# A change to a kernel

A Trainium2 kernel in raw Bass for eight cores. Each change is traced through the code before it is run; then its result is given, and at the end why.

## The inputs

From the reference program:

~~~python
kernel_name = 'mk_seq_postln_d1_jaxref_2048_8fdde7'
def setup_inputs(seed: int = 0):
    np.random.seed(seed)
    _w = jnp.asarray
    def _L0_attn_setup():
        import jax, jax.numpy as jnp
        import numpy as np
        import math
        H = 16
        DN = 128
        DR = 64
        DV = 128
        ROPE_BASE = 10000.0
        def _rope_cos_sin(seq_len, dim, dtype):
            inv_freq = 1.0 / ROPE_BASE ** (jnp.arange(0, dim, 2, dtype=jnp.float32) / dim)
            t = jnp.arange(seq_len, dtype=jnp.float32)
            freqs = t[:, None] * inv_freq[None, :]
            return (jnp.cos(freqs).astype(dtype), jnp.sin(freqs).astype(dtype))
        def _apply_rope(x, cos, sin):
            half = x.shape[-1] // 2
            x1, x2 = (x[..., :half], x[..., half:])
            c = cos[None, :, None, :]
            s = sin[None, :, None, :]
            return jnp.concatenate([x1 * c - x2 * s, x1 * s + x2 * c], axis=-1)
        key = jax.random.key(seed)
        ks = jax.random.split(key, 5)
        hidden = 2048
        B, S = (1, 2048)
        q_size = H * (DN + DR)
        v_size = H * DV
        std = 0.02
        return {'hidden_states': jax.random.normal(ks[0], (B, S, hidden), jnp.float32), 'Wq': jax.random.normal(ks[1], (q_size, hidden), jnp.float32) * std, 'Wk': jax.random.normal(ks[2], (q_size, hidden), jnp.float32) * std, 'Wv': jax.random.normal(ks[3], (v_size, hidden), jnp.float32) * std, 'Wo': jax.random.normal(ks[4], (hidden, v_size), jnp.float32) * std}
    _L0_attn_in = _L0_attn_setup()
    def _L0_ffn_setup():
        import jax, jax.numpy as jnp
        import numpy as np
        EPS = 1e-08
        def _quantize(w):
            gamma = jnp.mean(jnp.abs(w))
            return jnp.clip(jnp.round(w / (gamma + EPS)), -1.0, 1.0)
        def _bitlinear(x, w):
            return jnp.matmul(x, _quantize(w).T)
        key = jax.random.key(seed)
        k1, k2, k3, k4 = jax.random.split(key, 4)
        d, h = (2048, 5632)
        x = jax.random.normal(k1, (4, 2048, d), dtype=jnp.float32)
        w1 = jax.random.normal(k2, (h, d), dtype=jnp.float32)
        w2 = jax.random.normal(k3, (h, d), dtype=jnp.float32)
        w3 = jax.random.normal(k4, (d, h), dtype=jnp.float32)
        return {'x': x, 'w1': w1, 'w2': w2, 'w3': w3}
    _L0_ffn_in = _L0_ffn_setup()
    _d = {
        "L0_attn_hidden_states": _L0_attn_in["hidden_states"],
        "L0_attn_Wq": _L0_attn_in["Wq"],
        "L0_attn_Wk": _L0_attn_in["Wk"],
        "L0_attn_Wv": _L0_attn_in["Wv"],
        "L0_attn_Wo": _L0_attn_in["Wo"],
        "L0_ffn_w1": _L0_ffn_in["w1"],
        "L0_ffn_w2": _L0_ffn_in["w2"],
        "L0_ffn_w3": _L0_ffn_in["w3"],
    }
    _x0 = _d["L0_attn_hidden_states"]
    _d["L0_attn_hidden_states"] = jax.random.normal(jax.random.fold_in(jax.random.key(seed), 1), (2, 8192, 2048), dtype=_x0.dtype)
    del _x0
    return _d
~~~

## The kernel

This version passes the check below. Parts that the changes do not touch are left out, as marked.

~~~python
import math
from contextlib import ExitStack
import numpy as np
import concourse.bass as bass
import concourse.mybir as mybir
from concourse.bass_utils import run_bass_kernel_spmd
F32 = mybir.dt.float32
BF16 = mybir.dt.bfloat16
AF = mybir.ActivationFunctionType
ALU = mybir.AluOpType
AX = mybir.AxisListType
NCORE = 8
B, S, D = 2, 8192, 2048
H, DN, DR = 16, 128, 64
QK = H * (DN + DR)
FH = 5632
TOK = 2048
SC_NOPE = 1.0 / math.sqrt(128.0)
EPS_LN = 1e-5
GAMMA_EPS = 1e-8
W_NELEM = float(FH * D)
BASE = 16512
OUT_TOK = True
def rope_perm():
    perm = list(range(2048))
    for g in range(4):
        for i in range(4):
            perm += [2048 + (4 * g + i) * 64 + r for r in range(32)]
    for g in range(4):
        for i in range(4):
            perm += [2048 + (4 * g + i) * 64 + 32 + r for r in range(32)]
    return np.asarray(perm)
def rope_tables():
    inv_freq = (np.float32(1.0) / (np.float32(10000.0) ** (
        np.arange(0, DR, 2, dtype=np.float32) / np.float32(DR)))).astype(np.float32)
    t = np.arange(S, dtype=np.float32)
    freqs = t[:, None] * inv_freq[None, :]
    cos = np.cos(freqs).astype(np.float32)
    sin = np.sin(freqs).astype(np.float32)
    c2 = np.ascontiguousarray(np.tile(cos.T, (4, 1)))
    s2 = np.ascontiguousarray(np.tile(sin.T, (4, 1)))
    return c2, s2
class Mem:
    def __init__(self, nc):
        self.nc = nc
        self.top = BASE
        self.small()
        self.stage0 = self.top
        self.proj()
        self.top = self.stage0
        self.attn()
        self.top = self.stage0
        self.oproj()
        self.ffn()
    def put(self, name, cols, dtype, rows=128):
        size = cols * (4 if dtype == F32 else 2)
        off = (self.top + 31) // 32 * 32
        assert off + size <= 229344, (name, off, size)
        self.top = off + size
        return self.nc.alloc_sbuf_tensor_at(name, [rows, cols], dtype, offset=off)[:, :]
    def at(self, name, off, cols, dtype, rows=128):
        return self.nc.alloc_sbuf_tensor_at(name, [rows, cols], dtype, offset=off)[:, :]
# ... lines 63 to 115 left out
        assert self.top <= self.attn_off, self.top
        self.attn_o = self.at("attn_o", self.attn_off, 32768, BF16)
    def oproj(self):
        self.wo = self.put("wo", 32768, BF16)
        self.y = [self.put(f"y{i}", 2048, F32) for i in range(2)]
        self.x1s = [self.put(f"x1s{i}", 2048, BF16) for i in range(2)]
        assert self.top <= self.stage0 + 32 + 90112
    def ffn(self):
        self.x1t = self.at("x1t", self.attn_off, 32768, BF16)
        self.yb = [self.at(f"yb{i}", self.attn_off + 8192 * i, 2048, F32) for i in range(8)]
        self.top = self.stage0
        self.h = self.put("h_sb", 45056, BF16)
        self.top = (self.top + 63) // 32 * 32
        w0 = self.top
        self.wf = [self.put(f"wf{i}", 2048, F32) for i in range(3)]
        w1 = self.top
        self.sgA = self.put("sgA", 2048, BF16)
        self.sgB = self.put("sgB", 2048, BF16)
        self.wq = [self.put(f"wq{i}", 2048, BF16) for i in range(4)]
        w2 = self.top
        self.sig = [self.put(f"sig{i}", 512, F32) for i in range(2)]
        self.xr = [self.at(f"xr{i}", w1 + 22528 + 1024 * i, 512, BF16) for i in range(2)]
        assert self.top <= self.attn_off, self.top
        self.w3 = [self.at("w3_0", w0, 11264, BF16), self.at("w3_1", w1, 11264, BF16)]
        assert w0 + 22528 <= w1 and w1 + 24576 <= w2
        self.yst = [self.at(f"yst{i}", w2 + 2048 * i, 512, F32) for i in range(2)]
SEMS = (
    ["init"]
    + [f"x_in{i}" for i in range(4)] + [f"w_in{i}" for i in range(24)] + ["tab_in0", "tab_in1"]
    + [f"start{i}" for i in range(4)]
    + ["pe_chain", "act_evac", "dve_evac", "dve_rope", "sq_rope", "norm_mm", "norm_max", "norm_row", "norm_red"]
    + [f"k_out{i}" for i in range(6)] + [f"v_out{i}" for i in range(8)]
    + ["gt_in0", "gt_in1", "gamma_red", "gamma_acc", "gamma_pe", "gamma_act", "gamma_dve", "mh_dve", "mh_act"]
    + ["mh_pe", "mh_bc", "kq_in0", "kq_in1", "v_in0", "v_in1", "s_ready", "s_read", "l_acc", "l_join", "av_mm",
       "l_col", "l_inv", "l_row", "l_bc", "o_evac"]
    + ["eye_in", "wo_in", "xo_in0", "xo_in1", "o_mm", "y3", "y3_bn", "y3_mv", "y3_ln", "y3_rs", "x1_norm", "x1_out0", "x1_out1", "xt_mm",
       "xt_ev"]
    + ["wf_in0", "wf_in1", "wf_in2", "sgn_act", "quant", "w3_sign", "w3_quant", "w3_out", "up_mm", "sig_act", "h_out", "w3_in0", "w3_in1", "xr_in0",
       "xr_in1", "dn_mm", "y4", "y4_out0", "y4_out1"] + [f"yb_in{i}" for i in range(8)]
    + ["y5", "y5_bn", "y5_mv", "y5_ln", "y5_rs", "y5_norm"] + [f"fin{i}" for i in range(8)]
)
GAMMA = [(i, name, r) for i, name in enumerate(("w1t", "w2t", "w3t")) for r in range(44)]
NG = len(GAMMA)
UNITS = [(1, quad, c) for quad in range(5) for c in range(4)] \
    + [(0, quad, c) for quad in range(5) for c in range(4)] \
    + [(0, quad, c) for c in range(4, 12) for quad in range(5)] \
    + [(0, quad, c) for quad in range(5) for c in range(12, 16)]
NNORM = len(UNITS)
VCHUNKS = list(range(12, 16)) + list(range(12))
GAMMA_UNIT0 = 6
def unit_tiles(quad):
    return (16, 20, 17, 21, 18, 22, 19, 23) if quad == 4 else tuple(range(4 * quad, 4 * quad + 4))
class ProjCount:
    def __init__(self):
        self.first, self.unit, self.evac = [], [], []
        self.act_after, self.pairs_after = [], []
        self.x_end, self.w_end = {}, {}
        act = pairs = 0
        for u, (q, quad, c) in enumerate(UNITS):
            self.first.append(len(self.unit))
            for j, tl in enumerate(unit_tiles(quad)):
                self.unit.append(u)
                if quad == 4:
                    pairs += j % 2
                    self.evac.append(("dve_evac", pairs if j % 2 else pairs + 1))
                else:
                    act += 1
                    self.evac.append(("act_evac", act))
                self.x_end[c] = self.w_end[(0 if q else 24) + tl] = len(self.unit)
            self.act_after.append(act)
            self.pairs_after.append(pairs)
        self.n_qk, self.act_qk = len(self.unit), act
        for i, c in enumerate(VCHUNKS):
            for _ in range(16):
                act += 1
                self.evac.append(("act_evac", act))
            self.x_end[c if c >= 12 else 16 + c] = self.n_qk + 16 * (i + 1)
        self.n = len(self.evac)
        self.act = act
P = ProjCount()
ROPE_UNITS = [u for u, (_, quad, _) in enumerate(UNITS) if quad == 4]
GAMMA_OF = {u: i for i, u in enumerate([u for u, (_, quad, _) in enumerate(UNITS) if quad < 4 and u >= GAMMA_UNIT0])}
GAMMA_V0 = len(GAMMA_OF)
def pe_proj(pe, m, s, pp):
    def norm(u):
        _, quad, _ = UNITS[u]
        b = 3072 + 512 * (u % 2)
        if quad == 4:
            pe.wait_ge(s["sq_rope"], P.pairs_after[u])
        else:
            pe.wait_ge(s["act_evac"], P.act_after[u])
        if u >= 2:
            pe.wait_ge(s["norm_max"], u - 1)
        for j in range(4):
            ps = pp[32 * j:32 * j + 32, b:b + 512]
            if quad == 4:
                ch = P.first[u] + 2 * j
                pe.matmul(ps, m.ones_bf, m.sqs[ch % 8], start=True, stop=False)
                mm = pe.matmul(ps, m.ones_bf, m.sqs[(ch + 1) % 8], start=False, stop=True)
            else:
                mm = pe.matmul(ps, m.ones_bf, m.sqs[(P.first[u] + j) % 8], start=True, stop=True)
        mm.then_inc(s["norm_mm"], 1)
    for f in range(16):
        if f % 4 == 0:
            pe.wait_ge(s[f"start{f // 4}"], 80)
        for tl in range(4):
            mm = pe.matmul(pp[:, 512 * tl:512 * tl + 512], m.w[:, tl * 2048 + f * 128:tl * 2048 + f * 128 + 128],
                           m.x[0][:, f * 512:(f + 1) * 512], start=(f == 0), stop=(f == 15))
            if f == 15:
                mm.then_inc(s["pe_chain"], 1)
    for u, (q, quad, c) in enumerate(UNITS):
        if u == 0:
            continue
        x = m.x[c % 4]
        if quad == 0 and (q or c >= 4):
            pe.wait_ge(s[f"x_in{c % 4}"], 16 * (c // 4 + (1 if c % 4 else 0)))
        for j, tl in enumerate(unit_tiles(quad)):
            ch = P.first[u] + j
            if c == 0:
                pe.wait_ge(s[f"w_in{tl}"], (16 if q else 32) - (16 if tl < 4 else 0))
            if ch >= 6:
                name, value = P.evac[ch - 6]
# ... lines 238 to 242 left out
            mm.then_inc(s["pe_chain"], 1)
            if j == 1 and u:
                norm(u - 1)
    for i, c in enumerate(VCHUNKS):
        x = m.x[c % 4]
        if c < 12:
            pe.wait_ge(s[f"x_in{c % 4}"], 16 * (c // 4 + (5 if c % 4 else 4)))
        for dvc in range(4):
            if i == 0:
                pe.wait_ge(s[f"w_in{4 * dvc}"], 48 if dvc else 32)
            for tb in range(4):
                ch = P.n_qk + 16 * i + 4 * dvc + tb
# ... lines 255 to 261 left out
                mm.then_inc(s["pe_chain"], 1)
            if i == 0 and dvc == 0:
                norm(NNORM - 1)
            if i == 15 and dvc == 0:
                pe.wait_ge(s["gamma_acc"], 3)
                pe.wait_ge(s["norm_max"], NNORM)
                pe.matmul(pp[0:1, 3072:3076], m.ones_f[:, 0:1], m.gacc, start=True, stop=True).then_inc(s["gamma_pe"], 1)
            if i == 15 and dvc == 1:
                pe.wait_ge(s["gamma_dve"], 1)
                pe.matmul(pp[:, 3584:3587], m.ones_row, m.grow[0:1, 0:3], start=True, stop=True).then_inc(
# ... lines 272 to 274 left out
NQB = 64
SUM_AT = 6
KQ_DMAS = 10
def tile_slot(QB, t):
    return QB * 32 + t + (QB - (1 if t < SUM_AT else 0) if QB else 0)
def sum_slot(QB):
    return tile_slot(QB + 1, SUM_AT) - 1 if QB + 1 < NQB else tile_slot(QB, 31) + 1
def pe_attn(pe, m, s, pp):
    pe.wait_ge(s["act_evac"], P.act)
# ... lines 284 to 299 left out
    def row_sum(QB):
        sl = sum_slot(QB)
        b = 1024 * (sl % 3)
        pe.wait_ge(s["s_read"], sl - 2)
        pe.wait_ge(s["l_join"], QB + 1)
        for j in range(4):
            for half in range(2):
                q = 512 * half + 128 * j
                mm = pe.matmul(pp[32 * j:32 * j + 32, b:b + 128], m.ones_f, m.lacc[QB % 2][:, q:q + 128],
                               start=(half == 0), stop=(half == 1))
        mm.then_inc(s["s_ready"], 1)
    for QB in range(NQB):
# ... lines 312 to 316 left out
        for t in range(0, 32, 2):
            if QB and t == SUM_AT:
                row_sum(QB - 1)
            for x in range(2):
# ... lines 321 to 346 left out
def pe_oproj(pe, m, s, pp):
    for tb in range(16):
        pe.wait_ge(s["o_evac"], 61 + tb // 4)
        for j in range(4):
            c = tb * 4 + j
            if tb == 0:
                pe.wait_ge(s["s_read"], sum_slot(NQB - 1) + 1)
                pe.wait_ge(s["wo_in"], 256)
            else:
                pe.wait_ge(s["y3"], c - 3)
            for h in range(16):
                mm = pe.matmul(pp[:, 512 * j:512 * j + 512], m.attn_o[:, h * 2048 + tb * 128:h * 2048 + tb * 128 + 128],
                               m.wo[:, h * 2048 + j * 512:h * 2048 + j * 512 + 512], start=(h == 0), stop=(h == 15))
            mm.then_inc(s["o_mm"], 1)
            if j == 2 and tb:
                pe_turn(pe, m, s, pp, tb - 1)
def pe_turn(pe, m, s, pp, tb):
    pe.wait_ge(s["x1_norm"], tb + 1)
    if tb == 0:
        pe.wait_ge(s["eye_in"], 16)
        pe.wait_ge(s["o_evac"], 64)
    for j in range(4):
        if tb:
            pe.wait_ge(s["xt_ev"], 4 * tb + j - 3)
        for i in range(4):
            k = 4 * j + i
            mm = pe.matmul(pp[:, 2048 + 512 * j + 128 * i:2048 + 512 * j + 128 * i + 128],
                           m.x1s[tb % 2][:, k * 128:(k + 1) * 128], m.eye, start=True, stop=True)
        mm.then_inc(s["xt_mm"], 1)
def pe_ffn(pe, m, s, pp):
    for fh in range(2):
        for o in range(22):
            go = fh * 22 + o
            for tc in range(4):
                u = 4 * go + tc
                b = 1024 * (u % 4)
                if u >= 4:
                    pe.wait_ge(s["h_out"], u - 3)
                else:
                    pe.wait_ge(s["xt_ev"], (16, 32, 62, 64)[tc])
                    pe.wait_ge(s["y3"], 64)
                if fh == 1 and o == 0:
                    pe.wait_ge(s["y4"], 64)
                for x in range(2):
                    if tc == 0:
                        pe.wait_ge(s["quant"], 2 * go + x + 1)
                    wq = m.wq[(2 * go + x) % 4]
                    for f in range(16):
                        mm = pe.matmul(pp[:, b + 512 * x:b + 512 * x + 512], wq[:, f * 128:(f + 1) * 128],
                                       m.x1t[:, f * 2048 + tc * 512:f * 2048 + tc * 512 + 512],
                                       start=(f == 0), stop=(f == 15))
                mm.then_inc(s["up_mm"], 1)
                if u == 0:
                    pe_turn(pe, m, s, pp, 15)
        pe.wait_ge(s["h_out"], 88 * (fh + 1))
        if fh == 0:
            for j in range(4):
                pe.wait_ge(s[f"w3_in{j % 2}"], 16 * (j // 2 + 1))
                for tb in range(16):
                    c = j * 16 + tb
                    if c >= 8:
                        pe.wait_ge(s["y4"], c - 7)
                    pe_down(pe, m, s, pp, c, tb, m.w3[j % 2])
        else:
            for hf in range(2):
                for j in range(4):
                    p = hf * 4 + j
                    pe.wait_ge(s[f"w3_in{p % 2}"], 16 * (p // 2 + 3))
                    for i in range(8):
                        c = p * 8 + i
                        if c >= 8:
                            pe.wait_ge(s["y5"], c - 7)
                        pe_down(pe, m, s, pp, c, hf * 8 + i, m.w3[p % 2])
def pe_down(pe, m, s, pp, c, tb, w3):
    b = 512 * (c % 8)
    for f in range(22):
        mm = pe.matmul(pp[:, b:b + 512], m.h[:, f * 2048 + tb * 128:f * 2048 + tb * 128 + 128],
                       w3[:, f * 512:(f + 1) * 512], start=(f == 0), stop=(f == 21))
    mm.then_inc(s["dn_mm"], 1)
def act_proj(act, m, s, pp):
    for u, (q, quad, c) in enumerate(UNITS):
        if quad == 4:
            continue
        for j in range(4):
            ch = P.first[u] + j
            ps = pp[:, 512 * (ch % 6):512 * (ch % 6) + 512]
            act.wait_ge(s["pe_chain"], ch + 1)
            if ch >= 6:
                act.wait_ge(s[f"k_out{ch % 6}"], 16 * (ch // 6))
                if P.evac[ch - 6][0] == "dve_evac":
                    act.wait_ge(s["sq_rope"], P.evac[ch - 6][1])
            if q:
                act.mul(out=m.kst[ch % 6], in_=ps, mul=SC_NOPE)
            else:
                act.copy(out=m.kst[ch % 6], in_=ps)
            if ch >= 8:
                act.wait_ge(s["norm_mm"], P.unit[ch - 8] + 1)
            act.activation(out=m.sqs[ch % 8], in_=ps, func=AF.Square, scale=SC_NOPE if q else 1.0).then_inc(
                s["act_evac"], 1)
    for i in range(16):
        v = m.vst[i % 2].rearrange("p (h k d) -> p h k d", h=16, k=4)
        for dvc in range(4):
            if i >= 2:
                act.wait_ge(s[f"v_out{4 * (i % 2) + dvc}"], 16 * (i // 2))
            for tb in range(4):
                ch = P.n_qk + 16 * i + 4 * dvc + tb
                act.wait_ge(s["pe_chain"], ch + 1)
                act.copy(out=v[:, 4 * dvc:4 * dvc + 4, tb, :],
                         in_=pp[:, 512 * (ch % 6):512 * (ch % 6) + 512].rearrange("p (h d) -> p h d", h=4)).then_inc(
                    s["act_evac"], 1)
            if i == 15 and dvc == 0:
                act.wait_ge(s["gamma_pe"], 1)
                act.copy(out=m.grow, in_=pp[0:1, 3072:3076]).then_inc(s["gamma_act"], 1)
            if i == 15 and dvc == 1:
                act.wait_ge(s["gamma_pe"], 2)
                act.copy(out=m.thr, in_=pp[:, 3584:3587]).then_inc(s["gamma_act"], 1)
# ... lines 463 to 470 left out
def act_attn(act, m, s, pp):
    act.wait_ge(s["mh_bc"], 1)
    def row_sum(QB):
        sl = sum_slot(QB)
        act.wait_ge(s["s_ready"], sl + 1)
        if QB:
            act.wait_ge(s["l_col"], 16 * QB)
        act.copy(out=m.lrow, in_=pp[:, 1024 * (sl % 3):1024 * (sl % 3) + 128]).then_inc(s["s_read"], 1)
    for QB in range(NQB):
        h = QB // 4
        for t in range(32):
            if QB and t == SUM_AT:
                row_sum(QB - 1)
            g = QB * 32 + t
# ... lines 485 to 494 left out
    def turn(tb):
        for j in range(4):
            act.wait_ge(s["xt_mm"], 4 * tb + j + 1)
            act.copy(out=m.x1t.rearrange("p (k n) -> p k n", k=16)[:, 4 * j:4 * j + 4, tb * 128:(tb + 1) * 128],
                     in_=pp[:, 2048 + 512 * j:2560 + 512 * j].rearrange("p (k n) -> p k n", k=4)).then_inc(
                s["xt_ev"], 1)
    for tb in range(16):
# ... lines 502 to 510 left out
def act_rstd(act, m, s, y, tb):
    act.wait_ge(s[y + "_mv"], tb + 1)
    if tb >= 2:
        act.wait_ge(s["x1_norm" if y == "y3" else "y5_norm"], tb - 1)
    elif y == "y5":
        act.wait_ge(s["x1_norm"], 16)
    act.activation(out=m.lnv[tb % 2], in_=m.mv[tb % 2][:, 1:2], func=AF.Ln, bias=m.eps).then_inc(s[y + "_ln"], 1)
    act.wait_ge(s[y + "_ln"], tb + 1)
    act.activation(out=m.rstd[tb % 2], in_=m.lnv[tb % 2], func=AF.Exp, scale=-0.5).then_inc(s[y + "_rs"], 1)
def act_sign(act, m, s, n):
    x, o = n % 2, n // 2
    act.wait_ge(s[f"wf_in{x}"], 16 * (o + 1))
    if n:
        act.wait_ge(s["quant"], n)
    if x == 0 and o:
        act.wait_ge(s["w3_out"], 16 * o)
    act.sign(out=m.sgA, in_=m.wf[x], bias=m.negthr[:, x:x + 1])
    act.sign(out=m.sgB, in_=m.wf[x], bias=m.thr[:, x:x + 1]).then_inc(s["sgn_act"], 1)
def act_sign3(act, m, s, o):
    act.wait_ge(s["wf_in2"], 16 * (o + 1))
    act.wait_ge(s["quant"], 2 * (o + 1))
    act.sign(out=m.sgA, in_=m.wf[2], bias=m.negthr[:, 2:3])
    act.sign(out=m.sgB, in_=m.wf[2], bias=m.thr[:, 2:3]).then_inc(s["w3_sign"], 1)
def act_ffn(act, m, s, pp):
    for fh in range(2):
        for o in range(22):
            go = fh * 22 + o
            for tc in range(4):
                u = 4 * go + tc
                act.wait_ge(s["up_mm"], u + 1)
                if u >= 2:
                    act.wait_ge(s["h_out"], u - 1)
                if fh == 1 and o == 0 and tc < 2:
                    act.wait_ge(s[f"y4_out{tc}"], 16 * 32)
                act.activation(out=m.sig[u % 2], in_=pp[:, 1024 * (u % 4):1024 * (u % 4) + 512], func=AF.Sigmoid,
                               scale=0.5).then_inc(s["sig_act"], 1)
                if tc < 2 and o < 21:
                    act_sign(act, m, s, 2 * (go + 1) + tc)
                if tc == 2 and o < 21:
                    act_sign3(act, m, s, go + 1)
        if fh == 0:
            act.wait_ge(s["dn_mm"], 64)
            act_sign(act, m, s, 44)
            act_sign(act, m, s, 45)
            act_sign3(act, m, s, 22)
    for tb in range(16):
        act_rstd(act, m, s, "y5", tb)
def dve_proj(dve, m, s, pp):
    def norm_max(u):
        q, quad, c = UNITS[u]
        col = quad * 4 + c if q else 20 + quad * 16 + c
        dve.wait_ge(s["norm_mm"], u + 1)
        dve.tensor_reduce(out=m.nmx[:, col:col + 1], in_=pp[:, 3072 + 512 * (u % 2):3584 + 512 * (u % 2)], axis=AX.X,
                          op=ALU.max).then_inc(s["norm_max"], 1)
    def gamma(gi):
        dve.wait_ge(s[f"gt_in{gi % 2}"], 16 * (gi // 2 + 1))
        dve.tensor_reduce(out=m.gpart[:, gi:gi + 1], in_=m.gt[gi % 2], axis=AX.X, op=ALU.add,
                          apply_absolute_value=True).then_inc(s["gamma_red"], 1)
    def rope(u, n_unit):
        for i in range(4):
# ... lines 571 to 598 left out
            dve.tensor_tensor(out=q2, in0=k2, in1=k2, op=ALU.mult).then_inc(s["sq_rope"], 1)
    for u, (q, quad, c) in enumerate(UNITS):
        if quad == 4:
            rope(u, ROPE_UNITS.index(u))
        if u:
            norm_max(u - 1)
        if u in GAMMA_OF:
            gamma(GAMMA_OF[u])
    norm_max(NNORM - 1)
    for n in range(NG - GAMMA_V0):
# ... lines 609 to 622 left out
    dve.tensor_scalar(out=m.negthr, in0=m.thr, scalar1=-1.0, scalar2=None, op0=ALU.mult).then_inc(s["gamma_dve"], 1)
def dve_bound(dve, m, s):
    v = m.nvals.rearrange("a (j n) -> a j n", j=4)
    dve.wait_ge(s["norm_row"], 64)
    dve.tensor_reduce(out=m.qred.rearrange("a (j q) -> a j q", j=4),
                      in_=v[:, :, 0:20].rearrange("a j (q c) -> a j q c", c=4), axis=AX.X, op=ALU.max)
    dve.tensor_reduce(out=m.kred.rearrange("a (j q) -> a j q", j=4),
                      in_=v[:, :, 20:100].rearrange("a j (q c) -> a j q c", c=16), axis=AX.X, op=ALU.max).then_inc(
        s["norm_red"], 1)
    dve.wait_ge(s["norm_red"], 1)
    for g in range(4):
        for red, at in ((m.kred, 40), (m.qred, 56)):
            mh = dve.tensor_scalar(out=m.nrow[0:1, at + 4 * g:at + 4 * g + 4],
                                   in0=red.rearrange("a (j q) -> a q j", j=4)[:, g, :],
                                   scalar1=red[0:1, 5 * g + 4:5 * g + 5], scalar2=None, op0=ALU.add)
    mh.then_inc(s["mh_dve"], 1)
    dve.wait_ge(s["mh_dve"], 1)
    dve.tensor_tensor(out=m.nrow[0:1, 72:88], in0=m.nrow[0:1, 40:56], in1=m.nrow[0:1, 56:72],
                      op=ALU.mult).then_inc(s["mh_dve"], 1)
INV_AT = 14
EVAC_AT = 22
def dve_attn(dve, m, s, pp):
    def invert(QB):
        dve.wait_ge(s["l_col"], 16 * (QB + 1))
        if QB >= 2:
            dve.wait_ge(s["l_row"], 16 * (QB - 1))
        dve.reciprocal(out=m.rcol[QB % 2], in_=m.lcol[QB % 2]).then_inc(s["l_inv"], 1)
    def join(QB):
        dve.wait_ge(s["l_acc"], 32 * (QB + 1))
        dve.tensor_tensor(out=m.lacc[QB % 2], in0=m.lacc[QB % 2], in1=m.lodd[QB % 2], op=ALU.add).then_inc(
            s["l_join"], 1)
    def evacuate(QB):
        h, q0 = QB // 4, (QB % 4) * 512
        b = 3072 + 512 * (QB % 2)
        dve.wait_ge(s["l_bc"], 16 * (QB + 1))
        dve.wait_ge(s["av_mm"], 32 * (QB + 1))
        dve.tensor_tensor(out=m.attn_o[:, h * 2048 + q0:h * 2048 + q0 + 512], in0=pp[:, b:b + 512], in1=m.rl,
                          op=ALU.mult).then_inc(s["o_evac"], 1)
    for QB in range(NQB):
        for t in range(32):
            g = QB * 32 + t
            if QB and t == 1:
                join(QB - 1)
            if QB and t == INV_AT:
                invert(QB - 1)
            if QB and t == EVAC_AT:
                evacuate(QB - 1)
            dve.wait_ge(s["s_read"], tile_slot(QB, t) + 1)
            acc = (m.lacc, m.lodd)[t % 2][QB % 2]
            if t < 2:
                if QB >= 2:
                    dve.wait_ge(s["s_ready"], sum_slot(QB - 2) + 1)
                dve.tensor_copy(out=acc, in_=m.pt[g % 4]).then_inc(s["l_acc"], 1)
            else:
                dve.wait_ge(s["l_acc"], g - 1)
                dve.tensor_tensor(out=acc, in0=acc, in1=m.pt[g % 4], op=ALU.add).then_inc(s["l_acc"], 1)
    join(NQB - 1)
    invert(NQB - 1)
    evacuate(NQB - 1)
def dve_oproj(dve, m, s, pp):
    for tb in range(16):
        y, mv, rs = m.y[tb % 2], m.mv[tb % 2], m.rstd[tb % 2]
        for j in range(4):
            c = tb * 4 + j
            sl = slice(j * 512, (j + 1) * 512)
            dve.wait_ge(s["o_mm"], c + 1)
            dve.wait_ge(s[f"xo_in{tb % 2}"], 16 * (tb // 2 + 1))
            dve.tensor_tensor(out=y[:, sl], in0=pp[:, sl], in1=y[:, sl], op=ALU.add).then_inc(s["y3"], 1)
            dve.wait_ge(s["y3"], c + 1)
            if tb >= 2:
                dve.wait_ge(s["y3_mv"], tb - 1)
            dve.bn_stats(out=m.bst[tb % 2][:, 6 * j:6 * j + 6], in_=y[:, sl]).then_inc(s["y3_bn"], 1)
        dve.wait_ge(s["y3_bn"], 4 * tb + 4)
        if tb >= 2:
            dve.wait_ge(s["x1_norm"], tb - 1)
        dve.bn_aggr(out=mv, in_=m.bst[tb % 2]).then_inc(s["y3_mv"], 1)
        dve.wait_ge(s["y3_rs"], tb + 1)
        if tb >= 2:
            dve.wait_ge(s["xt_mm"], 4 * (tb - 1))
            dve.wait_ge(s[f"x1_out{tb % 2}"], 16 * (tb // 2))
        dve.tensor_scalar(out=m.x1s[tb % 2], in0=y, scalar1=mv[:, 0:1], scalar2=rs, op0=ALU.subtract,
                          op1=ALU.mult).then_inc(s["x1_norm"], 1)
        if tb == 12:
            dve_quant(dve, m, s, 0)
        if tb == 13:
            dve_quant(dve, m, s, 1)
            dve_quant3(dve, m, s, 0)
def dve_quant(dve, m, s, n):
    dve.wait_ge(s["sgn_act"], n + 1)
    if n >= 4:
        dve.wait_ge(s["up_mm"], 4 * (n // 2 - 1))
    dve.tensor_tensor(out=m.wq[n % 4], in0=m.sgA, in1=m.sgB, op=ALU.add).then_inc(s["quant"], 1)
def dve_quant3(dve, m, s, o):
    dve.wait_ge(s["w3_sign"], o + 1)
    dve.tensor_tensor(out=m.sgA, in0=m.sgA, in1=m.sgB, op=ALU.add).then_inc(s["w3_quant"], 1)
def dve_ffn(dve, m, s, pp):
    for fh in range(2):
        for o in range(22):
            go = fh * 22 + o
            for tc in range(4):
                u = 4 * go + tc
                b = 1024 * (u % 4) + 512
                dve.wait_ge(s["sig_act"], u + 1)
                if fh == 1 and o == 0:
                    dve.wait_ge(s["dn_mm"], 64)
                dve.tensor_tensor(out=m.h[:, o * 2048 + tc * 512:o * 2048 + tc * 512 + 512], in0=pp[:, b:b + 512],
                                  in1=m.sig[u % 2], op=ALU.mult).then_inc(s["h_out"], 1)
                if tc < 2 and o < 21:
                    dve_quant(dve, m, s, 2 * (go + 1) + tc)
                if tc == 2 and o < 21:
                    dve_quant3(dve, m, s, go + 1)
        if fh == 0:
            for j in range(4):
                for tb in range(16):
                    c = j * 16 + tb
                    dve.wait_ge(s["dn_mm"], c + 1)
                    dve.wait_ge(s[f"xr_in{c % 2}"], 16 * (c // 2 + 1))
                    if c >= 2:
                        dve.wait_ge(s[f"y4_out{c % 2}"], 16 * (c // 2))
                    dve.scalar_tensor_tensor(out=m.yst[c % 2], in0=pp[:, 512 * (c % 8):512 * (c % 8) + 512], scalar=0.25,
                                             in1=m.xr[c % 2], op0=ALU.mult, op1=ALU.add).then_inc(s["y4"], 1)
            dve_quant(dve, m, s, 44)
            dve_quant(dve, m, s, 45)
            dve_quant3(dve, m, s, 22)
    for hf in range(2):
        for j in range(4):
            for i in range(8):
                c = (hf * 4 + j) * 8 + i
                tb = hf * 8 + i
                y = m.yb[i]
                sl = slice(j * 512, (j + 1) * 512)
                dve.wait_ge(s["dn_mm"], 64 + c + 1)
                dve.wait_ge(s[f"yb_in{i}"], 16 * (hf + 1))
                dve.scalar_tensor_tensor(out=y[:, sl], in0=pp[:, 512 * (c % 8):512 * (c % 8) + 512], scalar=0.25,
                                         in1=y[:, sl], op0=ALU.mult, op1=ALU.add).then_inc(s["y5"], 1)
                dve.wait_ge(s["y5"], c + 1)
                if hf:
                    dve.wait_ge(s["y5_mv"], i + 1)
                else:
                    dve.wait_ge(s["y3_mv"], 16)
                dve.bn_stats(out=m.bst[i][:, 6 * j:6 * j + 6], in_=y[:, sl]).then_inc(s["y5_bn"], 1)
                if j == 3:
                    mv, rs = m.mv[tb % 2], m.rstd[tb % 2]
                    dve.wait_ge(s["y5_bn"], c + 1)
                    if tb >= 2:
                        dve.wait_ge(s["y5_norm"], tb - 1)
                    dve.bn_aggr(out=mv, in_=m.bst[i]).then_inc(s["y5_mv"], 1)
                    dve.wait_ge(s["y5_rs"], tb + 1)
                    dve.tensor_scalar(out=y, in0=y, scalar1=mv[:, 0:1], scalar2=rs, op0=ALU.subtract,
                                      op1=ALU.mult).then_inc(s["y5_norm"], 1)
def pool_init(pool, m, s):
    for t, v in ((m.ones_bf, 1.0), (m.ones_f, 1.0), (m.ones_row, 1.0), (m.eps, EPS_LN), (m.gacc, 0.0), (m.nrow, 0.0)):
        pool.memset(t, v).then_inc(s["init"], 1)
def pool_proj(pool, m, s, d):
    def x(n):
        c = n % 16
        if n >= 4:
            pool.wait_ge(s["pe_chain"], P.x_end[n - 4])
        pool.dma_start(out=m.x[c % 4], in_=d["xc"][c * 128:(c + 1) * 128, :]).then_inc(s[f"x_in{c % 4}"], 16)
    def w(n):
        tl = n % 24
        if n >= 24:
            pool.wait_ge(s["pe_chain"], P.w_end[n - 24])
        pool.dma_start(out=m.w[:, tl * 2048:(tl + 1) * 2048],
                       in_=d["wqt" if n < 24 else "wkt"][tl * 128:(tl + 1) * 128, :]).then_inc(s[f"w_in{tl}"], 16)
    for f in range(4):
        for tl in range(4):
            pool.dma_start(out=m.w[:, tl * 2048 + f * 512:tl * 2048 + f * 512 + 512],
                           in_=d["wqt"][tl * 128:(tl + 1) * 128, f * 512:(f + 1) * 512]).then_inc(s[f"start{f}"], 16)
        pool.dma_start(out=m.x[0][:, f * 2048:(f + 1) * 2048], in_=d["xc"][0:128, f * 2048:(f + 1) * 2048]).then_inc(
            s[f"start{f}"], 16)
    for n in range(1, 4):
        x(n)
    for n in list(range(4, 24)) + list(range(24, 40)) + [24 + tl for tl in unit_tiles(4)]:
        w(n)
    for n in range(4, 16):
        x(n)
    for dvc in range(4):
        pool.wait_ge(s["pe_chain"], P.w_end[24 + 4 * dvc + 3])
        pool.dma_start(out=m.wv[:, dvc * 8192:(dvc + 1) * 8192], in_=d["wvt"][dvc * 128:(dvc + 1) * 128, :]).then_inc(
            s[f"w_in{4 * dvc}"], 16)
    for n in range(16, 28):
        x(n)
def pool_attn(pool, m, s, d):
    def rows(h):
        pool.dma_start(out=m.wo[:, h * 2048:(h + 1) * 2048], in_=d["wot"][h * 128:(h + 1) * 128, :]).then_inc(
            s["wo_in"], 16)
    pool.dma_start(out=m.eye, in_=d["eye"]).then_inc(s["eye_in"], 16)
    for i in range(4):
        pool.wait_ge(s["av_mm"], 32 * (4 * i + 2) + 8)
        rows(12 + i)
    for i in range(12):
        pool.wait_ge(s["av_mm"], 32 * (60 + i // 3) + (3, 12, 20)[i % 3])
        rows(i)
def wait_proj_stores(e, s):
    for i in range(6):
        e.wait_ge(s[f"k_out{i}"], 16 * (P.n_qk // 6))
    for i in range(8):
        e.wait_ge(s[f"v_out{i}"], 16 * 8)
def sp_proj(sp, m, s, d):
    def gamma(gi):
        _, name, r = GAMMA[gi]
        if gi >= 2:
            sp.wait_ge(s["gamma_red"], gi - 1)
        sp.dma_start(out=m.gt[gi % 2], in_=d[name][r * 128:(r + 1) * 128, :]).then_inc(s[f"gt_in{gi % 2}"], 16)
    def tables(n):
        q, _, c = UNITS[ROPE_UNITS[n]]
        for i, name in enumerate(("cscq", "cssq") if q else ("csc", "css")):
            sp.dma_start(out=m.tab[n % 2][:, 512 * i:512 * i + 512], in_=d[name][:, c * 512:(c + 1) * 512]).then_inc(
                s[f"tab_in{n % 2}"], 16)
    tables(0)
    tables(1)
    for u, (q, quad, c) in enumerate(UNITS):
        dst = d["qscr" if q else "kscr"]
        if u in GAMMA_OF:
            gamma(GAMMA_OF[u])
        for j, tl in enumerate(unit_tiles(quad)):
            ch = P.first[u] + j
            name, value = P.evac[ch]
            sp.wait_ge(s[name], value)
            sp.dma_start(out=dst[tl * 128:(tl + 1) * 128, c * 512:(c + 1) * 512], in_=m.kst[ch % 6]).then_inc(
                s[f"k_out{ch % 6}"], 16)
        if quad == 4 and ROPE_UNITS.index(u) + 2 < len(ROPE_UNITS):
            tables(ROPE_UNITS.index(u) + 2)
    for i, c in enumerate(VCHUNKS):
        v = m.vst[i % 2].rearrange("p (h n) -> p h n", h=16)
        for dvc in range(4):
            n = 4 * i + dvc
            if GAMMA_V0 + n < NG:
                gamma(GAMMA_V0 + n)
            sp.wait_ge(s["act_evac"], P.act_qk + 4 * (n + 1))
            sp.dma_start(out=d["vscr"][dvc * 512:(dvc + 1) * 512, c * 512:(c + 1) * 512].rearrange(
                "(h p) n -> p h n", p=128), in_=v[:, 4 * dvc:4 * dvc + 4, :]).then_inc(s[f"v_out{4 * (i % 2) + dvc}"], 16)
            if n == 1:
                sp.wait_ge(s["norm_max"], NNORM)
                for j in range(4):
                    sp.dma_start(out=m.nvals[0:1, NNORM * j:NNORM * (j + 1)], in_=m.nmx[32 * j:32 * j + 1, :]).then_inc(
                        s["norm_row"], 16)
            if i == 15 and dvc == 0:
                sp.wait_ge(s["v_out0"], 16 * 8)
                sp.wait_ge(s["v_out4"], 16 * 8)
                sp_values(sp, m, s, d, 0)
        if i == 13:
            for k in range(6):
                sp.wait_ge(s[f"k_out{k}"], 16 * (P.n_qk // 6))
            sp_keys(sp, m, s, d, 0)
def sp_keys(sp, m, s, d, h):
    p = h % 2
    cb = 2048 + (h // 4) * 128 + (h % 4) * 32
    kq = s[f"kq_in{p}"]
    sp.dma_start(out=m.qn[p], in_=d["qscr"][h * 128:(h + 1) * 128, :]).then_inc(kq, 16)
    for r in (0, 64):
        sp.dma_start(out=m.qr[p][r:r + 32, :], in_=d["qscr"][cb:cb + 32, :]).then_inc(kq, 16)
        sp.dma_start(out=m.qr[p][r + 32:r + 64, :], in_=d["qscr"][cb + 512:cb + 544, :]).then_inc(kq, 16)
    sp.dma_start(out=m.kn[p], in_=d["kscr"][h * 128:(h + 1) * 128, :]).then_inc(kq, 16)
    for r, k0 in ((0, 0), (64, 4096)):
        sp.dma_start(out=m.kr[p][r:r + 32, :], in_=d["kscr"][cb:cb + 32, k0:k0 + 4096]).then_inc(kq, 16)
        sp.dma_start(out=m.kr[p][r + 32:r + 64, :], in_=d["kscr"][cb + 512:cb + 544, k0:k0 + 4096]).then_inc(kq, 16)
def sp_values(sp, m, s, d, h):
    sp.dma_start(out=m.vh[h % 2], in_=d["vscr"][h * 128:(h + 1) * 128, :]).then_inc(s[f"v_in{h % 2}"], 16)
def sp_attn(sp, m, s, d):
    def head(h):
        if h >= 2:
            sp.wait_ge(s["s_ready"], tile_slot(4 * (h - 2) + 3, 31) + 1)
        sp_keys(sp, m, s, d, h)
        if h >= 2:
            sp.wait_ge(s["av_mm"], 128 * (h - 1))
        sp_values(sp, m, s, d, h)
# ... lines 891 to 895 left out
    for QB in range(NQB):
        sp.wait_ge(s["s_read"], sum_slot(QB) + 1)
        sp.dma_start(out=m.lcol[QB % 2], in_=m.lrow[0:128:32, :]).then_inc(s["l_col"], 16)
        sp.wait_ge(s["l_inv"], QB + 1)
        row = d["rscr"][QB % 2:QB % 2 + 1, :]
        sp.dma_start(out=row.rearrange("a (p n) -> (a p) n", n=4), in_=m.rcol[QB % 2]).then_inc(s["l_row"], 16)
        sp.wait_ge(s["l_row"], 16 * (QB + 1))
        if QB:
            sp.wait_ge(s["o_evac"], QB)
        sp.dma_start(out=m.rl, in_=row.broadcast_to([128, 512])).then_inc(s["l_bc"], 16)
        if QB % 4 == 3 and QB // 4 + 2 < 16:
            head(QB // 4 + 2)
def sp_oproj(sp, m, s, d):
    def load(tb):
        sp.dma_start(out=m.y[tb % 2], in_=d["xo"][tb * 128:(tb + 1) * 128, :]).then_inc(s[f"xo_in{tb % 2}"], 16)
    sp.wait_ge(s["av_mm"], 32 * NQB)
    load(0)
    load(1)
    sp_wf(sp, m, s, d, 0)
    for tb in range(16):
        sp.wait_ge(s["x1_norm"], tb + 1)
        sp.dma_start(out=d["x1scr"][tb * 128:(tb + 1) * 128, :], in_=m.x1s[tb % 2]).then_inc(s[f"x1_out{tb % 2}"], 16)
        if tb < 14:
            load(tb + 2)
        if tb == 14:
            sp_wf(sp, m, s, d, 1)
            sp_w3q(sp, m, s, d, 0)
def sp_wf(sp, m, s, d, o):
    for x, name in enumerate(("w1t", "w2t", "w3t")):
        if o:
            sp.wait_ge(s["w3_sign" if x == 2 else "sgn_act"], o if x == 2 else 2 * o - 1 + x)
        sp.dma_start(out=m.wf[x], in_=d[name][o * 128:(o + 1) * 128, :]).then_inc(s[f"wf_in{x}"], 16)
def sp_w3q(sp, m, s, d, o):
    sp.wait_ge(s["w3_quant"], o + 1)
    r0, f = o // 22 * 512, o % 22
    sp.dma_start(out=d["w3qg"][r0:r0 + 512, f * 512:(f + 1) * 512].rearrange("(j p) n -> p j n", p=128),
                 in_=m.sgA.rearrange("p (j n) -> p j n", j=4)).then_inc(s["w3_out"], 16)
def sp_w3(sp, m, s, d, fh, j, p):
    sp.dma_start(out=m.w3[p % 2], in_=d["w3qg"][(fh * 4 + j) * 128:(fh * 4 + j + 1) * 128, :]).then_inc(
        s[f"w3_in{p % 2}"], 16)
def sp_ffn(sp, m, s, d):
    def xr(c):
        j, tb = c // 16, c % 16
        sp.dma_start(out=m.xr[c % 2], in_=d["x1scr"][tb * 128:(tb + 1) * 128, j * 512:(j + 1) * 512]).then_inc(
            s[f"xr_in{c % 2}"], 16)
    def yb(tb):
        sp.dma_start(out=m.yb[tb % 8], in_=d["y2scr"][tb * 128:(tb + 1) * 128, :]).then_inc(s[f"yb_in{tb % 8}"], 16)
    for o in range(2, 22):
        sp_wf(sp, m, s, d, o)
        sp_w3q(sp, m, s, d, o - 1)
    sp_w3q(sp, m, s, d, 21)
    sp.wait_ge(s["x1_out0"], 16 * 8)
    sp.wait_ge(s["x1_out1"], 16 * 8)
    sp.wait_ge(s["w3_out"], 16 * 22)
    sp_w3(sp, m, s, d, 0, 0, 0)
    sp.wait_ge(s["up_mm"], 88)
    sp.wait_ge(s["quant"], 44)
    xr(0)
    xr(1)
    sp_w3(sp, m, s, d, 0, 1, 1)
    for c in range(64):
        if c in (16, 32):
            sp.wait_ge(s["dn_mm"], c)
            sp_w3(sp, m, s, d, 0, c // 16 + 1, c // 16 + 1)
        if c == 48:
            sp.wait_ge(s["dn_mm"], c)
            sp_wf(sp, m, s, d, 22)
        j, tb = c // 16, c % 16
        sp.wait_ge(s["y4"], c + 1)
        sp.dma_start(out=d["y2scr"][tb * 128:(tb + 1) * 128, j * 512:(j + 1) * 512], in_=m.yst[c % 2]).then_inc(
            s[f"y4_out{c % 2}"], 16)
        if c + 2 < 64:
            xr(c + 2)
    for o in range(23, 44):
        sp_wf(sp, m, s, d, o)
        sp_w3q(sp, m, s, d, o - 1)
    sp_w3q(sp, m, s, d, 43)
    sp.wait_ge(s["w3_out"], 16 * 44)
    sp_w3(sp, m, s, d, 1, 0, 4)
    sp.wait_ge(s["up_mm"], 176)
    sp.wait_ge(s["y4_out0"], 16 * 32)
    sp.wait_ge(s["y4_out1"], 16 * 32)
    for tb in range(2):
        yb(tb)
    sp.wait_ge(s["quant"], 88)
    sp_w3(sp, m, s, d, 1, 1, 5)
    for tb in range(2, 8):
        yb(tb)
    for p in range(8):
        if p >= 1 and p < 7:
            sp.wait_ge(s["dn_mm"], 64 + 8 * p)
            sp_w3(sp, m, s, d, 1, (p + 1) % 4, p + 5)
        if p % 4 == 3:
            for i in range(8):
                tb = (p // 4) * 8 + i
                sp.wait_ge(s["y5_norm"], tb + 1)
                sp.dma_start(out=d["out"][tb * 128:(tb + 1) * 128, :], in_=m.yb[i]).then_inc(s[f"fin{i}"], 16)
            if p == 3:
                for i in range(8):
                    sp.wait_ge(s[f"fin{i}"], 16)
                    yb(8 + i)
    for i in range(8):
        sp.wait_ge(s[f"fin{i}"], 32)
def build_program():
    nc = bass.Bass("TRN2", target_bir_lowering=False)
    d = {}
    for name, shape in (("xc", [16 * 128, 16 * 512]), ("xo", [TOK, D]), ("eye", [128, 128]), ("wqt", [QK, D]), ("wkt", [QK, D]), ("wvt", [512, 4 * D]),
                        ("wot", [D, D]), ("w1t", [FH, D]), ("w2t", [FH, D]), ("w3t", [FH, D]), ("csc", [128, S]),
                        ("css", [128, S]), ("cscq", [128, TOK]), ("cssq", [128, TOK])):
        d[name] = nc.dram_tensor(name, shape, F32, kind="ExternalInput").ap()
    d["out"] = nc.dram_tensor("out", [TOK, D], F32, kind="ExternalOutput").ap()
    for name, shape, dt in (("kscr", [QK, S], BF16), ("vscr", [H * 128, S], BF16), ("qscr", [QK, TOK], BF16),
                            ("w3qg", [8 * 128, 22 * 512], BF16), ("x1scr", [TOK, D], BF16), ("y2scr", [TOK, D], F32),
                            ("rscr", [2, 512], F32)):
        d[name] = nc.dram_tensor(name, shape, dt, kind="Internal").ap()
    m = Mem(nc)
    with ExitStack() as stack:
        pp = stack.enter_context(nc.psum_tensor("pp", [128, 4096], F32))[:, :]
        s = {name: stack.enter_context(nc.semaphore(name)) for name in SEMS}
        with nc.Block() as block:
            @block.tensor
            def _(pe):
                pe.wait_ge(s["init"], 6)
                pe_proj(pe, m, s, pp)
                pe_attn(pe, m, s, pp)
                pe_oproj(pe, m, s, pp)
                pe_ffn(pe, m, s, pp)
            @block.scalar
            def _(act):
                act.wait_ge(s["init"], 6)
                act_proj(act, m, s, pp)
                act_attn(act, m, s, pp)
                act_oproj(act, m, s, pp)
                act_ffn(act, m, s, pp)
            @block.vector
            def _(dve):
                dve.wait_ge(s["init"], 6)
                dve_proj(dve, m, s, pp)
                dve_attn(dve, m, s, pp)
                dve_oproj(dve, m, s, pp)
                dve_ffn(dve, m, s, pp)
            @block.gpsimd
            def _(pool):
                pool_init(pool, m, s)
                pool_proj(pool, m, s, d)
                pool_attn(pool, m, s, d)
            @block.sync
            def _(sp):
                sp_proj(sp, m, s, d)
                sp_attn(sp, m, s, d)
                sp_oproj(sp, m, s, d)
                sp_ffn(sp, m, s, d)
# ... lines 1048 to 1077 left out
def kernel(L0_attn_hidden_states, L0_attn_Wq, L0_attn_Wk, L0_attn_Wv,
           L0_attn_Wo, L0_ffn_w1, L0_ffn_w2, L0_ffn_w3):
    in_maps = make_inputs(L0_attn_hidden_states, L0_attn_Wq, L0_attn_Wk,
                          L0_attn_Wv, L0_attn_Wo, L0_ffn_w1, L0_ffn_w2, L0_ffn_w3)
    nc = build_program()
    res = run_bass_kernel_spmd(nc, in_maps, core_ids=list(range(NCORE)))
    out = np.empty((B, S, D), dtype=np.float32)
    for c in range(NCORE):
        b, oq = c // 4, c % 4
        out[b, oq * TOK:(oq + 1) * TOK, :] = res.results[c]["out"]
    return out
~~~

## The check

Each version is built for the chip and then run in the instruction-level simulator with its race detector on. The run must end, and the outputs must be finite and agree with the reference within bounds. A version can fail by a data race, a semaphore race, a deadlock, NaN or inf, wrong values, a read of memory that it has not written, or a refusal by the build. The simulator fills memory that was never written with NaN and refuses most reads of bytes that still belong to an earlier tile.

## Change 1, to the kernel above

~~~diff
--- before.py
+++ after.py
@@ -151,7 +151,7 @@
     + ["eye_in", "wo_in", "xo_in0", "xo_in1", "o_mm", "y3", "y3_bn", "y3_mv", "y3_ln", "y3_rs", "x1_norm", "x1_out0", "x1_out1", "xt_mm",
        "xt_ev"]
     + ["wf_in0", "wf_in1", "wf_in2", "sgn_act", "quant", "w3_sign", "w3_quant", "w3_out", "up_mm", "sig_act", "h_out", "w3_in0", "w3_in1", "xr_in0",
-       "xr_in1", "dn_mm", "y4", "y4_out0", "y4_out1"] + [f"yb_in{i}" for i in range(8)]
+       "xr_in1", "dn_mm", "y4", "y4_out0", "y4_out1"] + [f"yb_in{i}" for i in range(8)] + [f"yq_in{i}" for i in range(8)]
     + ["y5", "y5_bn", "y5_mv", "y5_ln", "y5_rs", "y5_norm"] + [f"fin{i}" for i in range(8)]
 )
 GAMMA = [(i, name, r) for i, name in enumerate(("w1t", "w2t", "w3t")) for r in range(44)]
@@ -162,7 +162,8 @@
     + [(0, quad, c) for quad in range(5) for c in range(12, 16)]
 NNORM = len(UNITS)
 VCHUNKS = list(range(12, 16)) + list(range(12))
-GAMMA_UNIT0 = 6
+GAMMA_UNIT0 = 12
+GAMMA_ROPE0 = 40
 def unit_tiles(quad):
     return (16, 20, 17, 21, 18, 22, 19, 23) if quad == 4 else tuple(range(4 * quad, 4 * quad + 4))
 class ProjCount:
@@ -194,7 +195,7 @@
         self.act = act
 P = ProjCount()
 ROPE_UNITS = [u for u, (_, quad, _) in enumerate(UNITS) if quad == 4]
-GAMMA_OF = {u: i for i, u in enumerate([u for u, (_, quad, _) in enumerate(UNITS) if quad < 4 and u >= GAMMA_UNIT0])}
+GAMMA_OF = {u: i for i, u in enumerate([u for u, (_, quad, _) in enumerate(UNITS) if u >= (GAMMA_UNIT0 if quad < 4 else GAMMA_ROPE0)])}
 GAMMA_V0 = len(GAMMA_OF)
 def pe_proj(pe, m, s, pp):
     def norm(u):
@@ -398,13 +399,14 @@
                 mm.then_inc(s["up_mm"], 1)
                 if u == 0:
                     pe_turn(pe, m, s, pp, 15)
-        pe.wait_ge(s["h_out"], 88 * (fh + 1))
         if fh == 0:
             for j in range(4):
                 pe.wait_ge(s[f"w3_in{j % 2}"], 16 * (j // 2 + 1))
                 for tb in range(16):
                     c = j * 16 + tb
-                    if c >= 8:
+                    if c < 8:
+                        pe.wait_ge(s["h_out"], 85 + c // 2)
+                    else:
                         pe.wait_ge(s["y4"], c - 7)
                     pe_down(pe, m, s, pp, c, tb, m.w3[j % 2])
         else:
@@ -414,7 +416,9 @@
                     pe.wait_ge(s[f"w3_in{p % 2}"], 16 * (p // 2 + 3))
                     for i in range(8):
                         c = p * 8 + i
-                        if c >= 8:
+                        if c < 8:
+                            pe.wait_ge(s["h_out"], 173 + c // 2)
+                        else:
                             pe.wait_ge(s["y5"], c - 7)
                         pe_down(pe, m, s, pp, c, hf * 8 + i, m.w3[p % 2])
 def pe_down(pe, m, s, pp, c, tb, w3):
@@ -658,6 +662,8 @@
         dve.wait_ge(s["av_mm"], 32 * (QB + 1))
         dve.tensor_tensor(out=m.attn_o[:, h * 2048 + q0:h * 2048 + q0 + 512], in0=pp[:, b:b + 512], in1=m.rl,
                           op=ALU.mult).then_inc(s["o_evac"], 1)
+    for i in range(4):
+        dve.wait_ge(s[f"v_out{i}"], 16 * 8)
     for QB in range(NQB):
         for t in range(32):
             g = QB * 32 + t
@@ -732,6 +738,7 @@
                 if tc == 2 and o < 21:
                     dve_quant3(dve, m, s, go + 1)
         if fh == 0:
+            dve.wait_ge(s["h_out"], 88)
             for j in range(4):
                 for tb in range(16):
                     c = j * 16 + tb
@@ -752,7 +759,10 @@
                 y = m.yb[i]
                 sl = slice(j * 512, (j + 1) * 512)
                 dve.wait_ge(s["dn_mm"], 64 + c + 1)
-                dve.wait_ge(s[f"yb_in{i}"], 16 * (hf + 1))
+                if hf or j:
+                    dve.wait_ge(s[f"yb_in{i}"], 16 * (hf + 1))
+                else:
+                    dve.wait_ge(s[f"yq_in{i}"], 16)
                 dve.scalar_tensor_tensor(out=y[:, sl], in0=pp[:, 512 * (c % 8):512 * (c % 8) + 512], scalar=0.25,
                                          in1=y[:, sl], op0=ALU.mult, op1=ALU.add).then_inc(s["y5"], 1)
                 dve.wait_ge(s["y5"], c + 1)
@@ -830,9 +840,9 @@
         for i, name in enumerate(("cscq", "cssq") if q else ("csc", "css")):
             sp.dma_start(out=m.tab[n % 2][:, 512 * i:512 * i + 512], in_=d[name][:, c * 512:(c + 1) * 512]).then_inc(
                 s[f"tab_in{n % 2}"], 16)
-    tables(0)
-    tables(1)
     for u, (q, quad, c) in enumerate(UNITS):
+        if u in (8, 9):
+            tables(u - 8)
         dst = d["qscr" if q else "kscr"]
         if u in GAMMA_OF:
             gamma(GAMMA_OF[u])
@@ -938,8 +948,12 @@
         j, tb = c // 16, c % 16
         sp.dma_start(out=m.xr[c % 2], in_=d["x1scr"][tb * 128:(tb + 1) * 128, j * 512:(j + 1) * 512]).then_inc(
             s[f"xr_in{c % 2}"], 16)
-    def yb(tb):
-        sp.dma_start(out=m.yb[tb % 8], in_=d["y2scr"][tb * 128:(tb + 1) * 128, :]).then_inc(s[f"yb_in{tb % 8}"], 16)
+    def yb(tb, c0=0):
+        sp.dma_start(out=m.yb[tb % 8][:, c0:2048], in_=d["y2scr"][tb * 128:(tb + 1) * 128, c0:2048]).then_inc(
+            s[f"yb_in{tb % 8}"], 16)
+    def yq(tb):
+        sp.dma_start(out=m.yb[tb][:, 0:512], in_=d["y2scr"][tb * 128:(tb + 1) * 128, 0:512]).then_inc(
+            s[f"yq_in{tb}"], 16)
     for o in range(2, 22):
         sp_wf(sp, m, s, d, o)
         sp_w3q(sp, m, s, d, o - 1)
@@ -975,12 +989,12 @@
     sp.wait_ge(s["up_mm"], 176)
     sp.wait_ge(s["y4_out0"], 16 * 32)
     sp.wait_ge(s["y4_out1"], 16 * 32)
-    for tb in range(2):
-        yb(tb)
+    for tb in range(8):
+        yq(tb)
     sp.wait_ge(s["quant"], 88)
     sp_w3(sp, m, s, d, 1, 1, 5)
-    for tb in range(2, 8):
-        yb(tb)
+    for tb in range(8):
+        yb(tb, 512)
     for p in range(8):
         if p >= 1 and p < 7:
             sp.wait_ge(s["dn_mm"], 64 + 8 * p)
~~~

### Trace

1. The diff, hunk by hunk.
 - `SEMS`: eight new names `yq_in0..7`.
 - `GAMMA_UNIT0` 6 to 12, new `GAMMA_ROPE0 = 40`; `GAMMA_OF` now also takes quad 4 units from 40 on. Touches `gt`, `gt_in*`, `gamma_red`, `GAMMA_V0`.
 - `pe_ffn`: the wait `h_out >= 88*(fh+1)` goes; for c < 8 it becomes `85 + c // 2` or `173 + c // 2`. Touches PSUM banks 0-7 and `h`.
 - `dve_attn`: four waits on `v_out0..3 >= 128`.
 - `dve_ffn`: a wait `h_out >= 88` before the first down half; `yq_in{i}` for hf 0, j 0.
 - `sp_proj`: `tables(0)`, `tables(1)` move to units 8 and 9.
 - `sp_ffn`: `yb` gains `c0`; new `yq` loads columns 0:512; the load loops change.

2. Semaphore count. Summing `SEMS`: 44 names up to `norm_red`, 58 with the stores, 67 with gamma, 83 to `o_evac`, 98 to `xt_ev`, 117 to `y4_out1`, 125 with `yb_in`, 133 with `yq_in`, 147 with the rest. The Trainium skill's overview gives 256 per core, of which some are reserved; 147 is below 256.

3. Gamma mapping. `UNITS` has 20+20+40+20 = 100 entries. Quad 4 units are 16-19, 36-39, 44, 49, ..., 79 and 96-99. Quad < 4 and u >= 12 gives 80 - 12 = 68; quad 4 and u >= 40 gives 8 + 4 = 12. `GAMMA_V0` = 80, and 132 - 80 = 52 remain, fitting the 64 slots n of the V loop under `if GAMMA_V0 + n < NG`. SP and DVE use the same map, and `gpart` column `gi` is unaffected. `gamma_acc` at i = 15 comes after n = 51 (i = 12). Part of the DVE tail after its loop header is left out; nothing is assumed of it.

4. Can SP and DVE block each other at a rope unit? SP at unit u runs `sp.wait_ge(s["gamma_red"], gi - 1)` before storing that unit's chunks. At u = 44 gi - 2 belongs to unit 42; DVE reduces it after `norm_max(41)`, whose matmul PE issues at j = 1 of unit 42. SP has by then issued the stores through unit 43. At u = 98 the wait is for unit 96's gamma, after `rope(96)`, and the stores of 96 and 97 are already issued. At u = 40 and 41 gi - 2 is unit 34 or 35. In the V loop n = 0 waits for unit 98's reduce, n = 1 for unit 99's, and n = 2 for gamma 80, loaded at n = 0 and reduced after `norm_max(99)`, which PE's `norm(NNORM - 1)` in V chunk 0 feeds. Every wait points backwards. Each `gt_in` semaphore has one load outstanding, since load gi waits for reduce gi - 2.

5. Tables. The first rope unit is 16, using `tables(0)`; 17 uses `tables(1)`. They are now issued after the stores of units 7 and 8, which need only ACT evacuations of quads 1 and 2. `tables(2)` still follows unit 16. The per-parity order of `tab_in` increments is unchanged, so rope's counts (in omitted lines) see the same values, only later.

6. Down projection, fh 0. Is `h` complete when PE reads it? c = 0 waits `h_out >= 85`, so units 0..84 are done, including o = 21, tc = 0, and tokens 0:512 of all 22 blocks. tb 0-3 need tc 0. tb 4 waits 87, needing 86; tb 7 waits 88. c = 8 comes after 88. While DVE still writes `h` for u = 85, its columns 21*2048+512 on are disjoint from PE's `21*2048 + tb*128`.

7. PSUM in the same place. Unit u uses banks 2*(u%4) and the next: u = 84 banks 0,1; 85 banks 2,3; 86 banks 4,5; 87 banks 6,7. c writes bank c. c = 0,1 wait 85, c = 2,3 wait 86, c = 4,5 wait 87, c = 6,7 wait 88. DVE's `h_out` follows `sig_act`, so ACT's read of the even bank is covered as well. PE never writes a bank still being read, and the other engines are on other banks. For fh 1, u = 172 has 172 % 4 = 0, and 173..176 repeat the pattern; tb = c there for c < 8.

8. What did the removed wait order through `dn_mm`? DVE's first `yst` write: `yst` sits at w2, on top of `sig`. `dn_mm >= 1` used to imply 88 h writes; now it implies only 85. The added `dve.wait_ge(s["h_out"], 88)` makes all of DVE's `sig` reads complete, and ACT's `sig` writes precede them. ACT waits `dn_mm >= 64` before signs, and SP waits 16, 32, 48; PE passed h_out 88 at c = 6, so those still imply it. In fh 1 DVE's y5 writes go to `yb` over `x1t`, not over `sig`, and need no such wait for `yst`.

9. `w3_0` over `wf` and `w3_1` over `sgA`, `sgB`, `wq`: the loads keep `w3_out`, `up_mm` and `quant` waits, so an earlier PE start reads only after `w3_in`. For p = 0 of fh 1 the target 16*3 = 48 equals the loads j = 0, j = 2 and p = 4 on `w3_in0`.

10. `yq` and `yb`. `yb0..7` cover 8*8192 = 65536 bytes, exactly `x1t`. `yq` is issued after `up_mm >= 176` and both `y4_out >= 512`, so the old `x1t` reads and the `y2scr` stores are finished. DVE for hf 0, j 0 waits `yq_in{i} >= 16` and touches columns 0:512. The concurrent `yb(tb, 512)` writes 512:2048, which are other bytes. j = 1 waits `yb_in{i} >= 16` first. At j = 3 the full-row normalise has both waits behind it on DVE.

11. Second half: `yb(8 + i)` uses c0 = 0, a full row, after `fin{i} >= 16`; DVE with hf = 1 waits `yb_in{i} >= 32` for j = 0 too. The two increments to `yb_in` are separated by DVE's wait, `y5_norm` and `fin`. Stores follow `y5_norm`, ordered after the `yq` data. No partial fill can satisfy a wait.

12. `dve_attn` waits. `v_out0..3` are the even V chunks, i = 0, 2, ..., 14: eight stores, 128 each, all issued in `sp_proj` before `sp_attn`. That SP code needs gamma reduces, `norm_max` and evacuations, all before `dve_attn` on DVE. The count is reached without help from attention. Which buffers it protects is in the omitted layout; it only adds order.

13. Weighing. The riskiest access is PE's early write of PSUM bank 0 with the `h` read at c = 0, closed by `pe.wait_ge(s["h_out"], 85 + c // 2)`; the lost order on `sig`/`yst` is closed by the added `h_out` 88 wait. The remaining doubt is in the omitted DVE tail and layout. A pass is forecast.

Verdict before the run: it passes the check (chance of passing: 89 in 100).

### Result

The version passed the check. It also gave the right result on a Trainium2 chip.

## Why change 1 passed

A near version failed with a semaphore race:

~~~text
SemaphoreRace: DVE (I-62933) waits for semaphore $217 yb_in0 >= 16, which can be met by SP (I-66262) (incremented it to 16) and also by SP (I-66272) (incremented it to 32): on hardware the wait may pass after either.
~~~

From that version to this one:

~~~diff
--- before.py
+++ after.py
@@ -152,5 +152,5 @@
        "xt_ev"]
     + ["wf_in0", "wf_in1", "wf_in2", "sgn_act", "quant", "w3_sign", "w3_quant", "w3_out", "up_mm", "sig_act", "h_out", "w3_in0", "w3_in1", "xr_in0",
-       "xr_in1", "dn_mm", "y4", "y4_out0", "y4_out1"] + [f"yb_in{i}" for i in range(8)]
+       "xr_in1", "dn_mm", "y4", "y4_out0", "y4_out1"] + [f"yb_in{i}" for i in range(8)] + [f"yq_in{i}" for i in range(8)]
     + ["y5", "y5_bn", "y5_mv", "y5_ln", "y5_rs", "y5_norm"] + [f"fin{i}" for i in range(8)]
 )
@@ -760,5 +760,8 @@
                 sl = slice(j * 512, (j + 1) * 512)
                 dve.wait_ge(s["dn_mm"], 64 + c + 1)
-                dve.wait_ge(s[f"yb_in{i}"], 48 if hf else 32 if j else 16)
+                if hf or j:
+                    dve.wait_ge(s[f"yb_in{i}"], 16 * (hf + 1))
+                else:
+                    dve.wait_ge(s[f"yq_in{i}"], 16)
                 dve.scalar_tensor_tensor(out=y[:, sl], in0=pp[:, 512 * (c % 8):512 * (c % 8) + 512], scalar=0.25,
                                          in1=y[:, sl], op0=ALU.mult, op1=ALU.add).then_inc(s["y5"], 1)
@@ -946,7 +949,10 @@
         sp.dma_start(out=m.xr[c % 2], in_=d["x1scr"][tb * 128:(tb + 1) * 128, j * 512:(j + 1) * 512]).then_inc(
             s[f"xr_in{c % 2}"], 16)
-    def yb(tb, c0=0, c1=2048):
-        sp.dma_start(out=m.yb[tb % 8][:, c0:c1], in_=d["y2scr"][tb * 128:(tb + 1) * 128, c0:c1]).then_inc(
+    def yb(tb, c0=0):
+        sp.dma_start(out=m.yb[tb % 8][:, c0:2048], in_=d["y2scr"][tb * 128:(tb + 1) * 128, c0:2048]).then_inc(
             s[f"yb_in{tb % 8}"], 16)
+    def yq(tb):
+        sp.dma_start(out=m.yb[tb][:, 0:512], in_=d["y2scr"][tb * 128:(tb + 1) * 128, 0:512]).then_inc(
+            s[f"yq_in{tb}"], 16)
     for o in range(2, 22):
         sp_wf(sp, m, s, d, o)
@@ -985,9 +991,9 @@
     sp.wait_ge(s["y4_out1"], 16 * 32)
     for tb in range(8):
-        yb(tb, 0, 512)
+        yq(tb)
     sp.wait_ge(s["quant"], 88)
     sp_w3(sp, m, s, d, 1, 1, 5)
     for tb in range(8):
-        yb(tb, 512, 2048)
+        yb(tb, 512)
     for p in range(8):
         if p >= 1 and p < 7:
~~~

The easiest place to break is the split load of each `yb` row. While DVE waits for columns 0:512 for `hf` 0, `j` 0, two SP loads per buffer can be in flight: columns 0:512, then 512:2048. In the near version both raised `yb_in{i}`, and DVE waited for 16, then 32. The message says that `yb_in0 >= 16` can be met by I-66262 or I-66272; the increments to 16 and to 32 are the first two on `yb_in0`, so these are the quarter load and the rest of the row. From this follows the rule for two DMAs on one semaphore: an increment that a wait does not count must be ordered after the wait or after the increments that the wait counts. The Trainium skill's DMA page gives the mechanism: a transfer's up to 16 engines finish independently, so two transfers sharing a semaphore can fill a count before the first has fully landed.

Here `yq` raises `yq_in{tb}`, and `dve.wait_ge(s[f"yq_in{i}"], 16)` can be met only by that load. `yb_in{i}` then receives 16 from `yb(tb, 512)` and a second 16 only from `yb(8 + i)`, which follows `fin{i}` and so DVE's earlier waits. The two in-flight writes also cover disjoint columns.

The early down projection holds by `85 + c // 2` and `173 + c // 2`; DVE's added `h_out` wait for 88 keeps `yst` off live `sig`.

The trace in hindsight. The forecast was right. Steps 10 and 11 decided it: separate semaphores for the two loads in flight, and the second `yb_in` increment held behind `fin{i}`. The recounted figures hold: 147 semaphores, 80 early gamma loads with 52 left, 65536 bytes of `yb`, and the bank table of step 7.

Step 12 is false in saying that the evacuations SP needs are "all before `dve_attn` on DVE": the 256 V evacuations that raise `act_evac` are `act.copy` on ScalarE. The wait still clears, since the printed lines of `act_proj` need only DVE work that precedes `dve_attn`.

Step 5's rope counts and step 13's doubt rest on omitted lines; the pass settles them for this build in the simulator. One chip run gave the right result.

To carry over. When a load is split so that a consumer can start on its first part, give each part in flight its own semaphore, and check that the next load on either semaphore is ordered after the wait on the previous one, or after the previous load's own increment.
